# A change to a kernel

A Trainium2 kernel in raw Bass. Each change is traced through the code before it is run; then its result is given, and at the end why.

## The reference

~~~python
import numpy as np
import jax
import jax.numpy as jnp
def _softmax(x, axis=-1):
    return jax.nn.softmax(x, axis=axis)
def _gelu(x):
    return jax.nn.gelu(x, approximate=True)
def _silu(x):
    return jax.nn.silu(x)
def _sigmoid(x):
    return jax.nn.sigmoid(x)
def _layernorm(x, axis=-1, eps=1e-05):
    m = jnp.mean(x, axis=axis, keepdims=True)
    v = jnp.var(x, axis=axis, keepdims=True)
    return (x - m) / jnp.sqrt(v + eps)
def _scatter_add(tgt, idx, src, axis=0):
    return tgt.at[idx].add(src)
def _segment_sum(src, seg, n):
    return jax.ops.segment_sum(src, seg, n)
kernel_name = 'mk_adj_ffn_d1_adj_r2_10da6a'
def setup_inputs(seed: int=0):
    np.random.seed(seed)
    _w = jnp.asarray
    def _rec_inputs():
        import jax
        import jax.numpy as jnp
        _gk = jax.random.key(seed)
        x = -0.0002928 + 1 * jax.random.normal(jax.random.fold_in(_gk, 1), (128, 64, 128), jnp.float32)
        _a = jax.random.bernoulli(jax.random.fold_in(_gk, 2), 0.125, (64, 64))
        _a = jnp.logical_or(_a, jnp.swapaxes(_a, -1, -2))
        _a = jnp.logical_or(_a, jnp.eye(64, dtype=bool))
        adj = _a.astype(jnp.int32)
        return (x, adj)
    x, adj = _rec_inputs()
    def _L0_gnn_setup():
        import jax, jax.numpy as jnp
        import numpy as np
        ALPHA = 0.2
        key = jax.random.key(seed)
        k1, k2, k3, k4 = jax.random.split(key, 4)
        B, N, Din, Dout = (8, 1024, 128, 128)
        h = jax.random.normal(k1, (B, N, Din), dtype=jnp.float32)
        adj = jax.random.randint(k2, (N, N), 0, 2, dtype=jnp.int32)
        w_bound = float(np.sqrt(6.0 / (Din + Dout)))
        a_bound = float(np.sqrt(6.0 / (2 * Dout + 1)))
        W = jax.random.uniform(k3, (Din, Dout), dtype=jnp.float32, minval=-w_bound, maxval=w_bound)
        a = jax.random.uniform(k4, (2 * Dout, 1), dtype=jnp.float32, minval=-a_bound, maxval=a_bound)
        return {'h': h, 'adj': adj, 'W': W, 'a': a}
    _L0_gnn_all = _L0_gnn_setup()
    _L0_gnn_in = {k: v for k, v in _L0_gnn_all.items() if k in ('W', 'a')}
    del _L0_gnn_all
    def _L0_ffn_setup():
        import jax, jax.numpy as jnp
        import numpy as np
        B, S, D, H, E, K = (8, 4096, 128, 512, 8, 2)
        key = jax.random.key(seed)
        ks = jax.random.split(key, 7)
        s_in = 1.0 / np.sqrt(D)
        s_hid = 1.0 / np.sqrt(H)
        return {'x': jax.random.normal(ks[0], (B, S, D), dtype=jnp.float32), 'Wg': jax.random.uniform(ks[1], (E, D), jnp.float32, -s_in, s_in), 'bg': jax.random.uniform(ks[2], (E,), jnp.float32, -s_in, s_in), 'W1': jax.random.uniform(ks[3], (E, H, D), jnp.float32, -s_in, s_in), 'b1': jax.random.uniform(ks[4], (E, H), jnp.float32, -s_in, s_in), 'W2': jax.random.uniform(ks[5], (E, D, H), jnp.float32, -s_hid, s_hid), 'b2': jax.random.uniform(ks[6], (E, D), jnp.float32, -s_hid, s_hid)}
    _L0_ffn_all = _L0_ffn_setup()
    _L0_ffn_in = {k: v for k, v in _L0_ffn_all.items() if k in ('Wg', 'bg', 'W1', 'b1', 'W2', 'b2')}
    del _L0_ffn_all
    return {'x': x, 'adj': adj, 'L0_gnn_W': _L0_gnn_in['W'], 'L0_gnn_a': _L0_gnn_in['a'], 'L0_ffn_Wg': _L0_ffn_in['Wg'], 'L0_ffn_bg': _L0_ffn_in['bg'], 'L0_ffn_W1': _L0_ffn_in['W1'], 'L0_ffn_b1': _L0_ffn_in['b1'], 'L0_ffn_W2': _L0_ffn_in['W2'], 'L0_ffn_b2': _L0_ffn_in['b2']}
def reference(x, adj, L0_gnn_W, L0_gnn_a, L0_ffn_Wg, L0_ffn_bg, L0_ffn_W1, L0_ffn_b1, L0_ffn_W2, L0_ffn_b2):
    import jax
    import jax.numpy as jnp
    def _L0_gnn_ref(h, adj, W, a):
        import jax, jax.numpy as jnp
        import numpy as np
        ALPHA = 0.2
        Wh = jnp.matmul(h, W)
        D = W.shape[1]
        e_src = jnp.matmul(Wh, a[:D])
        e_dst = jnp.matmul(Wh, a[D:])
        e = e_src + jnp.swapaxes(e_dst, 1, 2)
        e = jnp.where(e > 0, e, ALPHA * e)
        mask = (adj > 0)[None, :, :]
        e = jnp.where(mask, e, -jnp.inf)
        alpha_w = jax.nn.softmax(e, axis=-1)
        h_prime = jnp.matmul(alpha_w, Wh)
        return jax.nn.elu(h_prime)
    def _L0_ffn_ref(x, Wg, bg, W1, b1, W2, b2):
        import jax, jax.numpy as jnp
        import numpy as np
        B, S, D, H, E, K = (8, 4096, 128, 512, 8, 2)
        gate_scores = jnp.einsum('bsd,ed->bse', x, Wg) + bg
        topk_scores, topk_idx = jax.lax.top_k(gate_scores, K)
        topk_probs = jax.nn.softmax(topk_scores, axis=-1)
        combine = jnp.sum(topk_probs[..., None] * jax.nn.one_hot(topk_idx, E, dtype=x.dtype), axis=-2)
        out = jnp.zeros_like(x)
        for e in range(E):
            h = jax.nn.relu(jnp.einsum('bsd,hd->bsh', x, W1[e]) + b1[e])
            y = jnp.einsum('bsh,dh->bsd', h, W2[e]) + b2[e]
            out = out + combine[..., e:e + 1] * y
        return out
    x = x + _L0_gnn_ref(_layernorm(x, axis=-1), adj, L0_gnn_W, L0_gnn_a)
    x = x + _L0_ffn_ref(_layernorm(x, axis=-1), L0_ffn_Wg, L0_ffn_bg, L0_ffn_W1, L0_ffn_b1, L0_ffn_W2, L0_ffn_b2)
    return x
_drawn_inputs = setup_inputs
def setup_inputs(seed=0):
    import zlib
    import numpy as np
    out = dict(_drawn_inputs(seed))
    spreads = {}
    factors = {'L0_ffn_b1': 4.006, 'L0_ffn_b2': 3.186}
    for name, (base, spread) in spreads.items():
        noise = np.random.default_rng([zlib.crc32(name.encode()), seed]).standard_normal(out[name].shape)
        drawn = base * np.exp(spread * noise) if base else spread * noise
        out[name] = jnp.asarray(drawn.astype(out[name].dtype))
    for name, factor in factors.items():
        out[name] = (out[name] * factor).astype(out[name].dtype)
    return out
~~~

## The kernel

This version passes the check below. Parts that the changes do not touch are left out, as marked.

~~~python
import concourse.bass as bass
from concourse import mybir
from contextlib import ExitStack
F32 = mybir.dt.float32
F32R = mybir.dt.float32r
BF16 = mybir.dt.bfloat16
I32 = mybir.dt.int32
U32 = mybir.dt.uint32
ALU = mybir.AluOpType
ACT = mybir.ActivationFunctionType
AX = mybir.AxisListType.X
P = 128
NODES = 64
TOKENS = 128 * NODES
D = 128
H = 512
E = 8
SUB = 4
GROUP = SUB * P
GROUPS = TOKENS // GROUP
HC = H // P
WEIGHT, ID = D, D + 1
ROW = D + 2
CAP = TOKENS + GROUP
EPS = 1e-5
SLOPE = 0.2
AHEAD = 4
BATCHES = [slice(0, 1), slice(1, AHEAD)]
BATCH = AHEAD - 1
FULL = TOKENS // GROUP
BUFS = 4
QUADS = 7
POOL_SUMS = 4
PE_SUMS = 7
PE_FIRST = 4
WARM_START, WARM_FIRST = 10, 8
FILL_STEP, FILL_NORM = 3, 8
SURE = 4
SURE_BLOCKS = 2 * SURE
SURE_GROUPS = 11
MOST_BLOCKS = TOKENS * 2 // GROUP + 2 * E
STAGES = 5
MASKED = -1e30
META = 4
LOADS = 4
LEAD = 2
FIRST = 1
HIGH, LOW = 14, 15
C_IDENT = 0
C_BEFORE = C_IDENT + P
C_EXPERT = C_BEFORE + P
C_BASE = C_EXPERT + 2 * SUB * E
C_TOKEN = C_BASE + SUB * E
C_PAD = C_TOKEN + 2 * SUB
C_FULL = C_PAD + SUB
C_END = C_FULL + FULL
def shape_constants(np):
    c = np.zeros((P, C_END), np.float32)
    c[:, C_IDENT:C_IDENT + P] = np.eye(P)
    c[:, C_BEFORE:C_BEFORE + P] = np.triu(np.ones((P, P)), 1)
    c[:, C_EXPERT:C_BASE] = np.tile(np.arange(E), 2 * SUB)
    c[:, C_BASE:C_TOKEN] = np.tile(np.arange(E) * CAP, SUB)
    for k in range(2):
        c[:, C_TOKEN + k * SUB:C_TOKEN + (k + 1) * SUB] = (np.arange(P)[:, None] * SUB + np.arange(SUB)[None, :]
                                                           + k * TOKENS - GROUP)
    c[:, C_PAD:C_FULL] = 2 * TOKENS + np.arange(P)[:, None] * SUB + np.arange(SUB)[None, :]
    c[:, C_FULL:C_END] = GROUP * (np.arange(FULL) + 1)
    return c
def gnn_moe_kernel(nc, x, adj, w, wt, a, wg_t, bg, w1_t, b1_t, w2_t, b2_t, consts, out):
    ctx = ExitStack()
    with ctx:
        def sb(name, shape, dt=F32):
            return ctx.enter_context(nc.sbuf_tensor(name, shape, dt))
        def sem(name):
            return ctx.enter_context(nc.semaphore(name))
        slots = nc.dram_tensor("expert_slots", [E * CAP + LEAD * GROUP, ROW], F32, kind="Internal").ap()
        moe_rows = nc.dram_tensor("moe_rows", [2 * TOKENS + 2 * GROUP, D], F32, kind="Internal").ap()
        moe_groups = moe_rows[0:2 * TOKENS, :].rearrange("(k g p s) d -> k g p (s d)", k=2, s=SUB, p=P)
        x_groups = x.rearrange("(g s p) d -> g p s d", s=SUB, p=P)
        out_groups = out.rearrange("(g s p) d -> g p s d", s=SUB, p=P)
        cst = sb("cst", [P, C_END])
        ident = cst[:, C_IDENT:C_IDENT + P]
        expert_no = cst[:, C_EXPERT:C_BASE].rearrange("p (k s e) -> p k s e", k=2, s=SUB)
        ident_b = sb("ident_b", [P, P], BF16)
        before_b = sb("before_b", [P, P], BF16)
        ones_b = sb("ones_b", [P, P], BF16)
        log_v = sb("log_v", [P, BATCH, SUB])
        root = sb("root", [P, BATCH, SUB])
        square = sb("square", [P, BATCH, SUB])
        act_scratch = sb("act_scratch", [P, 1])
        pool_scratch = sb("pool_scratch", [P, 1])
        w_sb = sb("w_sb", [P, D])
        wt_sb = sb("wt_sb", [P, D])
        a_sb = sb("a_sb", [P, 2])
        a_rep = sb("a_rep", [P, 2, P])
        w_a = sb("w_a", [P, 2, P])
        adj_i = sb("adj_i", [P, P], I32)
        mask_b = sb("mask_b", [P, SUB, P], BF16)
        wg_sb = sb("wg_sb", [P, E])
        bg_sb = sb("bg_sb", [P, E])
        b1_sb = sb("b1_sb", [P, E, HC])
# ... lines 102 to 139 left out
        rows = [sb(f"rows{q}", [P, 2, SUB, ROW]) for q in range(2)]
# ... lines 141 to 178 left out
        ys = [hrelu, hexp, u, xn1]
        ysi = [sb(f"ysi{b}", [P, SUB], I32) for b in range(BUFS)]
        def moe_in(k, g):
            free = E if k == 0 else E - 1
            home = ((w1_raw, w2_raw), (w1_hi, w1_lo, w2_hi))[k][g // free][:, g % free]
            return home.bitcast(F32) if len(home.shape) == 2 else home.bitcast(F32).rearrange("p c d -> p (c d)")
        bank = [ctx.enter_context(nc.psum_tensor(f"bank{n}", [P, 512], F32)) for n in range(8)]
# ... lines 186 to 297 left out
        ys_ok = sem("ys_ok")
# ... lines 299 to 307 left out
        scattered = [sem(f"scattered{b}") for b in range(BUFS)]
        def tiles(ap):
            return ap[:, :].rearrange("p (t j) -> p t j", t=SUB)
        def later(n):
            return not isinstance(n, int) or n > 0
        def norms(gx):
            return 2 if not isinstance(gx, int) or gx + AHEAD < GROUPS else 1
        pe_groups = range(PE_FIRST, PE_FIRST + PE_SUMS)
        sum_banks = [bank[n] for n in range(8) if n != 5]
        def by_steps(eng, step, end=GROUPS + STAGES - 1):
            def at(t):
                step(t, [t - n if 0 <= t - n < GROUPS else None for n in range(STAGES)], t % 2, t // 2)
            for t in range(end):
                at(t)
        def block_bound(eng, e):
            return eng.value_load(until_i[0:1, e:e + 1], min_val=SURE_BLOCKS + 1, max_val=MOST_BLOCKS)
        def pairs_and_rest(eng):
            eng.wait_ge(pairs_ok, 1)
            return [eng.value_load(until_i[0:1, E + n:E + n + 1], min_val=1, max_val=most) for n, most in ((0, 2 * E), (1, 2))]
        def all_sent(eng, pairs, rest):
            for b in range(2):
                eng.wait_ge(scattered[b], pairs * (16 * SUB) + 16 * SUB * QUADS)
            eng.wait_ge(scattered[2], rest * (16 * SUB) + 16 * SUB * QUADS)
            eng.wait_ge(scattered[3], 16 * SUB * (QUADS + 1))
        def load_block(eng, first_row, i):
            eng.wait_ge(xs_ps, i + FIRST)
            eng.wait_ge(meta_ok, i + FIRST)
            eng.dma_start(xs[:, :, :], slots[bass.ds(first_row, GROUP), :].rearrange("(p s) r -> p s r", s=SUB)
                          ).then_inc(xs_in, 16)
        def sure_row(i):
            return i // 2 * CAP + i % 2 * GROUP
        def rest_row(e):
            return e * CAP + (2 * GROUP if e < SURE else 0)
        block = ctx.enter_context(nc.Block())
        @block.sync
        def _(sp):
            sp.dma_start(a_sb[:, :], a).then_inc(c_a, 16)
            sp.dma_start(cst[:, :], consts).then_inc(c_cst, 16)
            sp.dma_start(x_all[:, 0, :, :], x_groups[0]).then_inc(x_in[0], 16)
            sp.dma_start(wt_sb[:, :], wt).then_inc(c_wt, 16)
            sp.wait_ge(int_zeros, 1)
            sp.dma_start(adj_i[0:NODES, 0:NODES], adj).then_inc(c_adj0, 16)
            sp.dma_start(adj_i[NODES:P, NODES:P], adj).then_inc(c_adj1, 16)
            sp.dma_start(w_sb[:, :], w).then_inc(c_w, 16)
            sp.dma_start(x_all[:, 1, :, :], x_groups[1]).then_inc(x_in[1], 16)
            sp.dma_start(wg_sb[:, :], wg_t).then_inc(c_wg, 16)
            sp.dma_start(bg_sb[:, :], bg.partition_broadcast(P)).then_inc(c_bg, 16)
            for g in range(2, LOADS):
                sp.dma_start(x_all[:, g, :, :], x_groups[g]).then_inc(x_in[g], 16)
            with sp.Fori(1, GROUPS // LOADS) as m:
                for n in range(LOADS):
                    sp.wait_ge(x_in[n], 16 * m)
                    sp.dma_start(x_all[:, bass.ds(LOADS * m + n, 1), :, :],
                                 x_groups[bass.ds(LOADS * m + n, 1)].rearrange("g p s d -> p g s d")).then_inc(x_in[n], 16)
            sp.dma_start(w1_raw[:, :, :], w1_t).then_inc(c_w1, 16)
            sp.dma_start(w2_raw[:, :, :, :], w2_t).then_inc(c_w2, 16)
            sp.dma_start(b1_sb[:, :, :], b1_t).then_inc(c_b1, 16)
            sp.dma_start(b2_sb[:, :], b2_t).then_inc(c_b2, 16)
            def pass_on(m, q):
                g = 2 * m + q
                xn2_due, sent, passed = [v if isinstance(v, int) else nc.snap(v) for v in
                                         (SUB * g + SUB, 16 * 2 * SUB * m, 32 * g)]
                sp.wait_ge(xn2_ok, xn2_due)
                if later(m):
                    sp.wait_ge(rows_out[q], sent)
                if later(g):
                    sp.wait_ge(rowx_ok, passed)
                for k in range(2):
                    sp.dma_start(rows[q][:, k, :, 0:D], xn2[q][:, :, :]).then_inc(rowx_ok, 16)
            for q in range(2):
                pass_on(0, q)
# ... lines 379 to 405 left out
            def read_plane(k, g):
                sp.dma_start(moe_in(k, g), moe_groups[k, g]).then_inc((moe_got, moe_got1)[k][g], 16)
# ... lines 408 to 418 left out
        def _(pool):
# ... lines 420 to 423 left out
            nc.gpsimd.tensor_copy(pad_rows[:, 0, :, ID].bitcast(I32), cst[:, C_PAD:C_FULL]).then_inc(pads_ok, 1)
            nc.gpsimd.tensor_scalar(pad_rows[:, 1, :, ID].bitcast(I32), cst[:, C_PAD:C_FULL], float(GROUP), None, ALU.add).then_inc(pads_ok, 1)
            pool.wait_ge(pads_ok, 2)
            for n in range(LOADS):
# ... lines 428 to 432 left out
            def step(t, groups, q, m):
                gr = groups[4]
                if gr is not None:
                    pool.wait_ge(slot_ok, gr + 1)
                    pool.wait_ge(rowx_ok, 32 * (gr + 1))
                    pool.sem_inc(stood, 1)
                    for k in range(2):
                        for j in range(SUB):
                            nc.gpsimd.indirect_dma_start(
                                out=slots, out_offset=bass.IndirectOffsetOnAxis(
                                    ap=slot_i[q][:, k * SUB + j:k * SUB + j + 1], axis=0),
                                in_=rows[q][:, k, j, :], in_offset=None).then_inc(rows_out[q], 16)
            by_steps(pool, step)
            def send_rows(i, b, landings=()):
                pool.wait_ge(ys_ok, i + (FIRST + 2))
                pool.sem_inc(stood, 1)
                for t in range(SUB):
                    if t == SUB // 2 and landings:
                        for of, sent in landings:
                            pool.wait_ge(scattered[of], sent * (16 * SUB))
                        pool.sem_inc(landed, 1)
                    nc.gpsimd.indirect_dma_start(
                        out=moe_rows, out_offset=bass.IndirectOffsetOnAxis(ap=ysi[b][:, t:t + 1], axis=0),
                        in_=ys[b][:, t, :], in_offset=None).then_inc(scattered[b], 16)
            def pool_sum(g):
                pool.wait_ge(moe_got[g], 16)
                x2 = x_all[:, g, :, :].rearrange("p s d -> p (s d)")
                nc.gpsimd.tensor_tensor(x2, x2, moe_in(0, g), ALU.add).then_inc(pool_sum_ok, 1)
            with pool.Fori(0, QUADS) as m:
                for b in range(BUFS):
                    send_rows(BUFS * m + b, b)
            for b in range(BUFS - 1):
                pool.wait_ge(scattered[b], QUADS * (16 * SUB))
            pool.sem_inc(landed, BUFS * QUADS - 1)
            pairs, rest = pairs_and_rest(pool)
            with pool.Fori(0, pairs) as n:
                send_rows(2 * n + BUFS * QUADS, 0, ((3, QUADS), (1, n + QUADS)))
                send_rows(2 * n + (BUFS * QUADS + 1), 1, ((0, n + (QUADS + 1)),))
            with pool.Fori(0, rest) as r:
                send_rows(2 * pairs + r + BUFS * QUADS, 2, ((1, pairs + QUADS), (2, r + QUADS)))
            send_rows(2 * pairs + rest + BUFS * QUADS, 3)
            pool.wait_ge(scattered[2], (rest + QUADS) * (16 * SUB))
            pool.sem_inc(landed, 1)
            pool_sum(GROUPS - POOL_SUMS)
            pool.wait_ge(scattered[3], (QUADS + 1) * (16 * SUB))
            pool.sem_inc(landed, 1)
            for g in range(GROUPS - POOL_SUMS + 1, GROUPS):
                pool_sum(g)
        @block.scalar
        def _(act):
            nc.scalar.preload_act_table_set("natural_log_exp_and_others")
            act.wait_ge(c_cst, 16)
            nc.scalar.copy(act_scratch[:, :], cst[:, 0:1]).then_inc(yb_ok, FIRST)
            def high_halves(e):
                act.wait_ge(c_w1, 16)
                act.wait_ge(c_w2, 16)
                nc.scalar.copy(w1_hi[:, bass.ds(e, 1), :].rearrange("p e h -> p (e h)"),
                               w1_raw[:, bass.ds(e, 1), :].rearrange("p e h -> p (e h)"))
                nc.scalar.copy(w2_hi[:, bass.ds(e, 1), :, :].rearrange("p e c d -> p (e c d)"),
                               w2_raw[:, bass.ds(e, 1), :, :].rearrange("p e c d -> p (e c d)")).then_inc(hi_ok, 1)
            act.wait_ge(wa_ps, 1)
            nc.scalar.copy(w_a[:, :, :], ps_setup[:, 0:2 * P].rearrange("p (k j) -> p k j", k=2)).then_inc(wa_ok, 1)
            def first_root(b):
                n = BATCHES[b].stop - BATCHES[b].start
                act.wait_ge(var1_ok, b + 1)
                if b > 0:
                    act.wait_ge(rstd1_ok, b)
                nc.scalar.activation(log_v[:, 0:n, :], var1[:, BATCHES[b], :], ACT.Ln).then_inc(log1_ok, 1)
                act.wait_ge(log1_ok, b + 1)
                nc.scalar.activation(root[:, 0:n, :], log_v[:, 0:n, :], ACT.Exp, scale=-0.5).then_inc(root1_ok, 1)
            def gap_exp(gl):
                act.wait_ge(gap_ok, gl + 1)
                nc.scalar.activation(gap_e[:, :], gap[:, :], ACT.Exp).then_inc(gape_ok, 1)
            def softmax_exp(g1):
                act.wait_ge(neg_ok, g1 + 1)
                if later(g1):
                    act.wait_ge(prob_ps, g1)
                for j in range(SUB):
                    nc.scalar.activation(prob[:, j, :], score[:, j, :], ACT.Exp, bias=neg_max[:, j:j + 1],
                                         accum_out=psum_row[:, j:j + 1]).then_inc(exp_ok, 1)
            def turned_prob(g1):
                act.wait_ge(prob_ps, g1 + 1)
                if later(g1):
                    act.wait_ge(av_ps, g1)
                nc.scalar.copy(prob_t[:, :, :], tiles(ps_tp)).then_inc(prob_t_ok, 1)
            def second_root(gx):
                act.wait_ge(var2_ok, gx + 1)
                n = norms(gx)
                nc.scalar.activation(log2_v[:, 0:n, :], var2[:, 0:n, :], ACT.Ln).then_inc(log2_ok, 1)
                act.wait_ge(log2_ok, gx + 1)
                nc.scalar.activation(root2[:, 0:n, :], log2_v[:, 0:n, :], ACT.Exp, scale=-0.5).then_inc(root2_ok, 1)
            def elu_relu(g1):
                act.wait_ge(av_ps, g1 + 1)
                act.wait_ge(inv_ok, g1 + 1)
                if later(g1):
                    act.wait_ge(u_ok, g1)
                for j in range(SUB):
                    last = nc.scalar.activation(hrelu[:, j, :], tiles(ps_av)[:, j, :], ACT.Relu, scale=inv_sum[:, j:j + 1])
                last.then_inc(hrelu_ok, 1)
            def elu_exp(g1):
                for j in range(SUB):
                    last = nc.scalar.activation(hexp[:, j, :], tiles(ps_av)[:, j, :], ACT.Exp, scale=inv_sum[:, j:j + 1])
                last.then_inc(hexp_ok, 1)
            def second_norm(gx, q):
                act.wait_ge(shift_ok, gx + 1)
                if later(gx - 1):
                    act.wait_ge(rowx_ok, 32 * (gx - 1))
                for j in range(SUB):
                    nc.scalar.activation(xn2[q][:, j, :], x_all[:, bass.ds(gx, 1), j, :].rearrange("p g d -> p (g d)"), ACT.Identity, bias=shift[:, j:j + 1],
                                         scale=rstds[:, bass.ds(gx, 1), 0, j]).then_inc(xn2_ok, 1)
            def turned_norm(gx):
                act.wait_ge(xn2_ps, gx + 1)
                if later(gx):
                    act.wait_ge(gate_ps, gx)
                nc.scalar.copy(xn2_t[:, :], ps_t3[:, :]).then_inc(xn2_t_ok, 1)
# ... lines 548 to 583 left out
            def round_x(i):
                act.wait_ge(xs_ps, i + FIRST + 1)
                nc.scalar.copy(xh[:, :], ps_x[:, :]).then_inc(xh_ok, 1)
            def hidden(i, e, c):
                act.wait_ge(h_ps, HC * i + (c + 1))
                nc.scalar.activation(hr[c], ps_h[c][:, :], ACT.Relu, bias=b1_sb[:, e, c:c + 1]
                                     ).then_inc(r_ok, 1)
                if c % 2:
                    nc.scalar.activation(hh[:, c, :], ps_h[c][:, :], ACT.Relu, bias=b1_sb[:, e, c:c + 1]
                                         ).then_inc(hh_odd_ok, 1)
            def result(i, e):
                act.wait_ge(y_ps, i + 1)
                nc.scalar.activation(yb[:, :], ps_y[:, :], ACT.Identity, bias=b2_sb[:, e:e + 1]
                                     ).then_inc(yb_ok, 1)
# ... lines 598 to 632 left out
            def pad(e):
                n = act.value_load(count_i[0:1, e:e + 1], min_val=0, max_val=TOKENS)
                act.dma_start(slots[bass.ds(n + e * CAP, GROUP), :].rearrange("(p s) r -> p s r", s=SUB),
                              pad_rows[:, e % 2, :, :]).then_inc(pads_out, 16)
# ... lines 637 to 667 left out
            for g in range(GROUPS):
                act.wait_ge(final_ok, g + 1)
                act.dma_start(out_groups[g], x_all[:, g, :, :]).then_inc(out_ok, 16)
            act.wait_ge(out_ok, 16 * GROUPS)
        @block.vector
        def _(dve):
# ... lines 674 to 677 left out
            nc.vector.memset(floor[:, SURE:E], 0.0)
            nc.vector.memset(ones8[:, :], 1.0).then_inc(meta_ok, FIRST)
            nc.vector.memset(yb[:, :], 0.0).then_inc(ys_ok, FIRST + 1)
            nc.vector.memset(meta[:, :, :, :], 0.0)
            nc.vector.memset(count_f[:, 0, :], 0.0).then_inc(start_ok, 1)
# ... lines 683 to 698 left out
            def first_stats(b):
# ... lines 700 to 709 left out
                dve.wait_ge(aggr1_ok, b + 1)
                nc.vector.tensor_scalar(var1[:, BATCHES[b], :], mv1[:, BATCHES[b], :, 1], EPS, None, ALU.add).then_inc(var1_ok, 1)
            def first_rstd(b):
                n = BATCHES[b].stop - BATCHES[b].start
                dve.wait_ge(root1_ok, b + 1)
                nc.vector.tensor_tensor(square[:, 0:n, :], root[:, 0:n, :], root[:, 0:n, :], ALU.mult).then_inc(square1_ok, 1)
                dve.wait_ge(square1_ok, 2 * b + 1)
                nc.vector.scalar_tensor_tensor(square[:, 0:n, :], square[:, 0:n, :], -0.5, var1[:, BATCHES[b], :], ALU.mult, ALU.mult
                                               ).then_inc(square1_ok, 1)
                dve.wait_ge(square1_ok, 2 * b + 2)
                nc.vector.scalar_tensor_tensor(rstd1[:, BATCHES[b], :], square[:, 0:n, :], 1.5, root[:, 0:n, :], ALU.add, ALU.mult
                                               ).then_inc(rstd1_ok, 1)
            def add_counts(gr):
# ... lines 723 to 725 left out
                nc.vector.tensor_tensor(rank[:, :, :], ps_rank.rearrange("p (t e) -> p t e", t=SUB),
                                        base[:, :, :], ALU.add).then_inc(rank_ok, 1)
                nc.vector.tensor_tensor(count_f[:, bass.ds(gr + 1, 1), :].rearrange("p g e -> p (g e)"), ps_count,
                                        count_f[:, bass.ds(gr, 1), :].rearrange("p g e -> p (g e)"), ALU.add
# ... lines 730 to 734 left out
            def add_bases(gr):
                dve.wait_ge(rank_ok, gr + 1)
                nc.vector.tensor_tensor(slot_p[:, :, :, :], chosen[:, :, :, :],
                                        rank[:, None, :, :].to_broadcast([P, 2, SUB, E]), ALU.mult
                                        ).then_inc(slotp_ok, 1)
                dve.wait_ge(count_ok, gr + 1)
                nc.vector.tensor_tensor(base[:, :, :], count_f[:, bass.ds(gr + 1, 1), :].to_broadcast([P, SUB, E]),
                                        cst[:, C_BASE:C_TOKEN].rearrange("p (t e) -> p t e", t=SUB), ALU.add
                                        ).then_inc(base_ok, 1)
            def write_slots(gr, q, m):
                dve.wait_ge(slotp_ok, gr + 1)
                if later(m - 2):
                    dve.wait_ge(rows_out[q], 16 * 2 * SUB * (m - 2))
                with nc.allow_low_precision(reason="one term of a sum is a slot's number, the others are zero"):
                    nc.vector.tensor_reduce(slot_i[q][:, :], slot_p[:, :, :, :].rearrange("p k t e -> p (k t) e"),
                                            AX, ALU.add).then_inc(slot_ok, 1)
            def elu_sum(gx):
                dve.wait_ge(hrelu_ok, gx + 1)
                dve.wait_ge(hexp_ok, gx + 1)
                nc.vector.scalar_tensor_tensor(u[:, :, :], hrelu[:, :, :], 1.0, hexp[:, :, :], ALU.add, ALU.min
                                               ).then_inc(u_ok, 1)
            def residual(gx):
                dve.wait_ge(u_ok, gx + 1)
                nc.vector.scalar_tensor_tensor(x_all[:, bass.ds(gx, 1), :, :].rearrange("p g s d -> p (g s) d"),
                                               u[:, :, :], -1.0,
                                               x_all[:, bass.ds(gx, 1), :, :].rearrange("p g s d -> p (g s) d"),
                                               ALU.add, ALU.add).then_inc(x2_ok, 1)
            def second_stats(gx):
                dve.wait_ge(x2_ok, gx + 1)
                dve.sem_inc(met, 1)
                for j in range(SUB):
                    last = nc.vector.bn_stats(bn2[:, j, :], x_all[:, bass.ds(gx, 1), j, :].rearrange("p g d -> p (g d)"))
                last.then_inc(stats2_ok, 1)
            def next_tokens(gl):
                if later(gl):
                    dve.wait_ge(rowid_ok, gl)
                    dve.wait_ge(token_ok, gl)
                nc.vector.tensor_scalar(token_f[:, :, :], token_f[:, :, :], float(GROUP), None, ALU.add).then_inc(token_ok, 1)
            def second_var(gx):
                dve.wait_ge(stats2_ok, gx + 1)
# ... lines 775 to 789 left out
            def choose(gl):
# ... lines 791 to 794 left out
                nc.vector.tensor_tensor(logit[:, :, :], gate.rearrange("p (t e) -> p t e", t=SUB),
                                        bg_sb[:, None, :].to_broadcast([P, SUB, E]), ALU.add).then_inc(logit_ok, 1)
                dve.wait_ge(logit_ok, gl + 1)
                dve.sem_inc(met, 1)
# ... lines 799 to 815 left out
            def choose_both(gl):
                dve.wait_ge(chosen_ok, gl + 1)
                if later(gl):
                    dve.wait_ge(rank_ps, gl)
                nc.vector.tensor_tensor(chosen_b[:, :, :], chosen[:, 0, :, :], chosen[:, 1, :, :], ALU.add
                                        ).then_inc(chosenb_ok, 1)
            def newton_1(gx):
                dve.wait_ge(root2_ok, gx + 1)
                n = norms(gx)
                nc.vector.tensor_tensor(square2[:, 0:n, :], root2[:, 0:n, :], root2[:, 0:n, :], ALU.mult).then_inc(square2_ok, 1)
            def newton_2(gx):
                n = norms(gx)
                dve.wait_ge(square2_ok, 2 * gx + 1)
                nc.vector.scalar_tensor_tensor(square2[:, 0:n, :], square2[:, 0:n, :], -0.5, var2[:, 0:n, :], ALU.mult, ALU.mult
                                               ).then_inc(square2_ok, 1)
            def newton_3(gx):
                n = norms(gx)
                dve.wait_ge(square2_ok, 2 * gx + 2)
                if later(gx):
                    dve.wait_ge(xn2_ok, SUB * gx)
                nc.vector.scalar_tensor_tensor(rstds[:, bass.ds(gx, 1), 0:n, :].rearrange("p g k s -> p (g k) s"), square2[:, 0:n, :],
                                               1.5, root2[:, 0:n, :], ALU.add, ALU.mult).then_inc(rstd2_ok, 1)
            def second_shift(gx):
                dve.wait_ge(rstd2_ok, gx + 1)
                nc.vector.scalar_tensor_tensor(shift[:, :], mv2[:, :, 0], -1.0,
                                               rstds[:, bass.ds(gx, 1), 0, :].rearrange("p g s -> p (g s)"), ALU.mult, ALU.mult
                                               ).then_inc(shift_ok, 1)
            def gap_sum(gl):
                dve.wait_ge(gape_ok, gl + 1)
                nc.vector.tensor_scalar(gap_1[:, :], gap_e[:, :], 1.0, None, ALU.add).then_inc(gap1_ok, 1)
            def first_weight(gl, q, m):
                if later(m + (q - 2)):
                    dve.wait_ge(rows_out[1 - q], 16 * 2 * SUB * (m + (q - 2)))
                dve.wait_ge(gap1_ok, gl + 1)
                nc.vector.reciprocal(rows[1 - q][:, 0, :, WEIGHT], gap_1[:, :]).then_inc(p1_ok, 1)
            def second_weight(gl, q):
                dve.wait_ge(p1_ok, gl + 1)
                nc.vector.tensor_tensor(rows[1 - q][:, 1, :, WEIGHT], gap_e[:, :], rows[1 - q][:, 0, :, WEIGHT], ALU.mult
                                        ).then_inc(p2_ok, 1)
            def row_ids(gl, q):
                dve.wait_ge(token_ok, gl + 1)
                dve.wait_ge(above_ok, gl + 1)
                nc.vector.scalar_tensor_tensor(rows[1 - q][:, 0, :, ID].bitcast(I32), above[:, :], float(TOKENS), token_f[:, 0, :],
                                               ALU.mult, ALU.add)
                nc.vector.scalar_tensor_tensor(rows[1 - q][:, 1, :, ID].bitcast(I32), above[:, :], -float(TOKENS), token_f[:, 1, :],
                                               ALU.mult, ALU.add).then_inc(rowid_ok, 1)
            def step(t, groups, q, m):
                g0, g1, gx, gl, gr = groups
# ... lines 864 to 936 left out
            def low_halves(e):
                dve.wait_ge(hi_ok, e + 1)
                for lo, raw, hi in ((w1_lo[:, bass.ds(e, 1), :], w1_raw[:, bass.ds(e, 1), :], w1_hi[:, bass.ds(e, 1), :]),
                                    (w2_lo[:, bass.ds(e, 1), :, :], w2_raw[:, bass.ds(e, 1), :, :],
                                     w2_hi[:, bass.ds(e, 1), :, :])):
                    flat = "p e h -> p (e h)" if raw is not None and len(raw.shape) == 3 else "p e c d -> p (e c d)"
                    last = nc.vector.tensor_tensor(lo.rearrange(flat), raw.rearrange(flat), hi.rearrange(flat).bitcast(F32),
                                                   ALU.subtract)
                last.then_inc(lo_ok, 1)
            def low_x(i):
                dve.wait_ge(xh_ok, i + 1)
                nc.vector.tensor_tensor(xl[:, :], ps_x[:, :], xh[:, :].bitcast(F32), ALU.subtract).then_inc(xl_ok, 1)
            def keep_meta(i):
                dve.wait_ge(xs_in, 16 * (i + 1))
                nc.vector.tensor_copy(meta[:, bass.ds(i & (META - 1), 1), :, :].rearrange("p n t k -> p (n t) k"),
                                      xs[:, :, WEIGHT:ROW]).then_inc(meta_ok, 1)
            def weigh(i, b, sent):
                kept = (i + META) & (META - 1)
                dve.wait_ge(meta_ok, i + FIRST + 1)
                dve.wait_ge(yt_ps, i + 2)
                if later(sent):
                    dve.wait_ge(scattered[b], sent * (16 * SUB))
                nc.vector.tensor_tensor(ys[b][:, :, :], tiles(ps_yt), meta[:, bass.ds(kept, 1), :, 0].rearrange("p n t -> p (n t)")
                                        [:, :, None].to_broadcast([P, SUB, D]), ALU.mult)
                nc.vector.tensor_copy(ysi[b][:, :], meta[:, bass.ds(kept, 1), :, 1].rearrange("p n t -> p (n t)").bitcast(I32)
                                      ).then_inc(ys_ok, 1)
            def halve(i, c):
                if c % 2 == 0:
                    dve.wait_ge(r_ok, HC * i + (c + 1))
                    nc.vector.tensor_copy(hh[:, c, :], hr[c]).then_inc(hh_even_ok, 1)
                if c == 0:
                    keep_meta(i + 1)
                if c % 2 == 0:
                    dve.wait_ge(hh_even_ok, HC // 2 * i + (c // 2 + 1))
                else:
                    dve.wait_ge(hh_odd_ok, HC // 2 * i + (c // 2 + 1))
                nc.vector.tensor_tensor(hl[:, c, :], hr[c], hh[:, c, :].bitcast(F32), ALU.subtract
                                        ).then_inc(hl_ok, 1)
            def turn(i, b, sent):
                dve.wait_ge(ys_ok, i + 1 + FIRST)
                for c in range(HC):
                    halve(i + 1, c)
                low_x(i + 2)
                weigh(i, b, sent)
            def block_table():
                dve.wait_ge(count_ok, GROUPS)
                nc.vector.tensor_scalar(blocks_i[:, :], count_f[:, GROUPS, :], 0.5 * GROUP - 0.5, 1.0 / GROUP, ALU.add, ALU.mult
                                        ).then_inc(blocks_ok, 1)
                nc.vector.tensor_copy(count_i[:, :], count_f[:, GROUPS, :])
                dve.wait_ge(blocks_ok, 1)
                nc.vector.tensor_tensor(blocks_r[:, :], blocks_i[:, :], sure[:, :], ALU.subtract).then_inc(blocks_ok, 1)
                dve.wait_ge(blocks_ok, 2)
                nc.vector.tensor_scalar(blocks_m[:, :], blocks_r[:, :], 1.0, None, ALU.max).then_inc(blocks_ok, 1)
                dve.wait_ge(blocks_ok, 3)
                nc.vector.tensor_tensor_scan(until_f[:, :], ones8[:, :], blocks_m[:, :], float(SURE_BLOCKS), ALU.mult, ALU.add).then_inc(blocks_ok, 1)
                dve.wait_ge(blocks_ok, 4)
                nc.vector.tensor_copy(until_i[:, 0:E], until_f[:, :]).then_inc(table_ok, 1)
            def drain():
                t = GROUPS + 1
                q, m = t % 2, t // 2
                last = GROUPS - 1
                add_counts(last - 2)
                add_bases(last - 2)
                write_slots(last - 2, q, m)
                keep_meta(0)
                low_x(0)
                elu_sum(last)
                residual(last)
                second_stats(last)
                next_tokens(last - 1)
                second_var(last)
                halve(0, 0)
                choose(last - 1)
                choose_both(last - 1)
                halve(0, 1)
                newton_1(last)
                newton_2(last)
# ... lines 1014 to 1018 left out
                row_ids(last - 1, q)
                halve(0, 2)
                add_counts(last - 1)
                add_bases(last - 1)
                write_slots(last - 1, 1 - q, (t + 1) // 2)
                halve(0, 3)
                low_x(1)
                next_tokens(last)
# ... lines 1027 to 1034 left out
                halve(1, 3)
                low_x(2)
                weigh(0, 0, 0)
                first_weight(last, 1 - q, (t + 1) // 2)
                second_weight(last, 1 - q)
# ... lines 1040 to 1043 left out
            drain()
            for b in range(1, BUFS):
                if b > 1:
                    low_halves(b)
                turn(b, b, 0)
            nc.vector.tensor_scalar(until_i[:, E:E + 1], until_f[:, E - 1:E], 0.5, 0.75 - FULL, ALU.mult, ALU.add
                                    ).then_inc(blocks_ok, 1)
            dve.wait_ge(blocks_ok, 5)
            nc.vector.tensor_copy(pairs_f[:, :], until_i[:, E:E + 1]).then_inc(blocks_ok, 1)
            dve.wait_ge(blocks_ok, 6)
            nc.vector.scalar_tensor_tensor(blocks_f[:, 0:1], pairs_f[:, :], -2.0, until_f[:, E - 1:E], ALU.mult, ALU.add
                                           ).then_inc(blocks_ok, 1)
            dve.wait_ge(blocks_ok, 7)
            nc.vector.tensor_scalar(until_i[:, E + 1:E + 2], blocks_f[:, 0:1], float(BUFS * QUADS + 1), None, ALU.subtract
                                    ).then_inc(pairs_ok, 1)
            nc.vector.tensor_scalar(late_f[:, :, :], count_f[:, 2:GROUPS:2, E - 2:E], float(GROUP - 1), 1.0 / GROUP, ALU.add, ALU.mult
                                    ).then_inc(late_ok, 1)
            dve.wait_ge(late_ok, 1)
            nc.vector.tensor_scalar(late_i[:, :, :], late_f[:, :, :], 0.5 - 0.5 / GROUP, None, ALU.subtract).then_inc(late_ok, 1)
            dve.wait_ge(late_ok, 2)
            nc.vector.tensor_copy(late_f[:, :, :], late_i[:, :, :]).then_inc(late_ok, 1)
            dve.wait_ge(late_ok, 3)
            nc.vector.tensor_tensor(late_i[:, :, :], late_f[:, :, :], until_f[:, None, E - 3:E - 1].to_broadcast([P, GROUPS // 2 - 1, 2]), ALU.add
                                    ).then_inc(late_ok, 1)
            with dve.Fori(1, BUFS + 1) as m:
                for b in range(BUFS):
                    turn(BUFS * m + b, b, m)
                low_halves(m + 3)
            with dve.Fori(BUFS + 1, QUADS) as m:
                for b in range(BUFS):
                    turn(BUFS * m + b, b, m)
            pairs, rest = pairs_and_rest(dve)
            with dve.Fori(0, pairs) as n:
                for b in range(2):
                    turn(2 * n + (BUFS * QUADS + b), b, n + QUADS)
            with dve.Fori(0, rest) as r:
                turn(2 * pairs + r + BUFS * QUADS, 2, r + QUADS)
            def low_sum(g):
                dve.wait_ge(moe_got[g], 16)
                x2 = x_all[:, g, :, :].rearrange("p s d -> p (s d)")
                nc.vector.tensor_tensor(x2, x2, moe_in(0, g), ALU.add).then_inc(sum_ok, 1)
            for g in range(PE_FIRST):
                low_sum(g)
            weigh(2 * pairs + rest + BUFS * QUADS, 3, QUADS)
            for g in range(PE_FIRST + PE_SUMS, GROUPS - POOL_SUMS):
                low_sum(g)
            for g in range(GROUPS):
                dve.wait_ge(moe_got1[g], 16)
                x2 = x_all[:, g, :, :].rearrange("p s d -> p (s d)")
                low = x2
                if g in pe_groups:
                    dve.wait_ge(pe_sum_ok, g - PE_FIRST + 1)
                    low = sum_banks[g - PE_FIRST][:, :]
                elif g >= GROUPS - POOL_SUMS:
                    dve.wait_ge(pool_sum_ok, g - (GROUPS - POOL_SUMS) + 1)
                else:
                    dve.wait_ge(sum_ok, GROUPS - POOL_SUMS - PE_SUMS)
                nc.vector.tensor_tensor(x2, low, moe_in(1, g), ALU.add).then_inc(final_ok, 1)
        @block.tensor
        def _(pe):
            def warm(n):
                for _ in range(n):
                    nc.tensor.matmul(tiles(ps_tp), ones_b[:, :], ones_b[:, None, :].to_broadcast([P, SUB, P]), start=True, stop=True)
            pe.wait_ge(ones_ok, 1)
            warm(WARM_START)
            pe.wait_ge(c_cst, 16)
            pe.wait_ge(c_wt, 16)
            pe.wait_ge(a_rep_ok, 1)
            nc.tensor.matmul(ps_setup[:, 0:P], wt_sb[:, :], a_rep[:, 0, :], start=True, stop=True).then_inc(xs_ps, FIRST)
            nc.tensor.matmul(ps_setup[:, P:2 * P], wt_sb[:, :], a_rep[:, 1, :], start=True, stop=True).then_inc(wa_ps, 1)
            warm(WARM_FIRST)
            def fill(tile, n):
                for _ in range(n):
                    nc.tensor.matmul(tiles(tile), ident_b[:, :], mask_b[:, :, :], start=True, stop=True)
            def prob_turns(g1):
                if later(g1):
                    pe.wait_ge(prob_t_ok, g1)
                fill(ps_tp, FILL_STEP)
                for j in range(SUB):
                    pe.wait_ge(exp_ok, SUB * g1 + (j + 1))
                    last = nc.tensor.transpose(tiles(ps_tp)[:, j, :], prob[:, j, :], ident)
                last.then_inc(prob_ps, 1)
            def attend(g1):
                pe.wait_ge(prob_t_ok, g1 + 1)
                pe.wait_ge(wh_ok, g1 + 1)
                if later(g1):
                    pe.wait_ge(hexp_ok, g1)
                for j in range(SUB):
                    last = nc.tensor.matmul(tiles(ps_av)[:, j, :], prob_t[:, j, :], wh[:, j, :], start=True, stop=True)
                last.then_inc(av_ps, 1)
            def rank(gl):
                pe.wait_ge(chosenb_ok, gl + 1)
                if later(gl):
                    pe.wait_ge(count_ok, gl)
                nc.tensor.matmul(ps_rank, before_b[:, :], chosen_b[:, :, :], start=True, stop=False)
                for j in range(SUB - 1):
                    nc.tensor.matmul(ps_rank[:, (j + 1) * E:SUB * E].rearrange("p (t e) -> p t e", e=E), ones_b[:, :],
                                     chosen_b[:, j:j + 1, :].to_broadcast([P, SUB - 1 - j, E]), start=False, stop=False)
                for j in range(SUB):
                    last = nc.tensor.matmul(ps_count, ones_b[:, :], chosen_b[:, j, :], start=False, stop=j == SUB - 1)
                last.then_inc(rank_ps, 1)
            def norm_turns(gx, q):
                for j in range(SUB):
                    pe.wait_ge(xn2_ok, SUB * gx + (j + 1))
                    last = nc.tensor.transpose(tiles(ps_t3)[:, j, :], xn2[q][:, j, :], ident)
                last.then_inc(xn2_ps, 1)
            def gates(gx, tile):
                pe.wait_ge(xn2_t_ok, gx + 1)
                if later(gx):
                    pe.wait_ge(logit_ok, gx)
                else:
                    pe.wait_ge(c_wg, 16)
                for j in range(SUB):
                    last = nc.tensor.matmul(tile[:, j * E:(j + 1) * E], xn2_t[:, j * P:(j + 1) * P], wg_sb[:, :],
                                            start=True, stop=True)
                last.then_inc(gate_ps, 1)
# ... lines 1160 to 1202 left out
            def transpose_x(i):
                pe.wait_ge(xs_in, 16 * (i + 1))
                for t in range(SUB):
                    last = nc.tensor.transpose(ps_x[:, t * P:(t + 1) * P], xs[:, t, 0:D], ident)
                last.then_inc(xs_ps, 1)
            def transpose_y(i):
                pe.wait_ge(yb_ok, i + (FIRST + 1))
                pe.wait_ge(ys_ok, i + (1 + FIRST))
                for t in range(SUB):
                    last = nc.tensor.transpose(ps_yt[:, t * D:(t + 1) * D], yb[:, t * P:(t + 1) * P], ident)
                last.then_inc(yt_ps, 1)
            def hidden(i, e, c):
                chunk = slice(c * P, (c + 1) * P)
                if c == 0:
                    pe.wait_ge(xh_ok, i + 1)
                nc.tensor.matmul(ps_h[c][:, :], w1_hi[:, e, chunk], xh[:, :], start=True, stop=False)
                nc.tensor.matmul(ps_h[c][:, :], w1_lo[:, e, chunk], xh[:, :], start=False, stop=False)
                if c == 0:
                    pe.wait_ge(xl_ok, i + 1)
                nc.tensor.matmul(ps_h[c][:, :], w1_hi[:, e, chunk], xl[:, :], start=False, stop=True
                                 ).then_inc(h_ps, 1)
            def result(i, e, c):
                if c % 2 == 0:
                    pe.wait_ge(hh_even_ok, HC // 2 * i + (c // 2 + 1))
                else:
                    pe.wait_ge(hh_odd_ok, HC // 2 * i + (c // 2 + 1))
                nc.tensor.matmul(ps_y[:, :], w2_hi[:, e, c, :], hh[:, c, :], start=c == 0, stop=False)
                nc.tensor.matmul(ps_y[:, :], w2_lo[:, e, c, :], hh[:, c, :], start=False, stop=False)
                pe.wait_ge(hl_ok, HC * i + (c + 1))
                last = nc.tensor.matmul(ps_y[:, :], w2_hi[:, e, c, :], hl[:, c, :], start=False, stop=c == HC - 1)
                if c == HC - 1:
                    last.then_inc(y_ps, 1)
            def expert_block(i, e):
                for c in range(HC):
                    hidden(i, e, c)
                transpose_x(i + 1)
                transpose_y(i - 1)
                for c in range(HC):
                    result(i, e, c)
# ... lines 1242 to 1284 left out
            for e in range(E):
                bounds.append(block_bound(pe, e))
                pe.wait_ge(lo_ok, e + 1)
                with pe.Fori(bounds[e], bounds[e + 1]) as i:
                    expert_block(i, e)
            transpose_y(bounds[E] - 1)
            pe.wait_ge(xh_ok, bounds[E] + 1)
            pe.wait_ge(xl_ok, bounds[E] + 1)
            for g in pe_groups:
                tile = sum_banks[g - PE_FIRST][:, :]
                pe.wait_ge(moe_got[g], 16)
                nc.tensor.matmul(tile, ident, x_all[:, g, :, :].rearrange("p s d -> p (s d)"), start=True, stop=False)
                nc.tensor.matmul(tile, ident, moe_in(0, g), start=False, stop=True).then_inc(pe_sum_ok, 1)
def kernel(x, adj, L0_gnn_W, L0_gnn_a, L0_ffn_Wg, L0_ffn_bg, L0_ffn_W1, L0_ffn_b1, L0_ffn_W2, L0_ffn_b2):
    import numpy as np
    import concourse.bacc as bacc
    from concourse.bass_utils import run_bass_kernel_spmd
    def laid(v):
        return np.ascontiguousarray(v)
    w1, w2 = np.asarray(L0_ffn_W1), np.asarray(L0_ffn_W2)
    arrays = {
        "x": laid(np.asarray(x).reshape(TOKENS, D)),
        "adj": laid(np.asarray(adj)),
        "w": laid(np.asarray(L0_gnn_W)),
        "wt": laid(np.asarray(L0_gnn_W).T),
        "a": laid(np.asarray(L0_gnn_a).reshape(2, D).T),
        "wg_t": laid(np.asarray(L0_ffn_Wg).T),
        "bg": laid(np.asarray(L0_ffn_bg)),
        "w1_t": laid(w1.transpose(2, 0, 1)),
        "b1_t": laid(np.asarray(L0_ffn_b1).reshape(E, HC, P).transpose(2, 0, 1)),
        "w2_t": laid(w2.reshape(E, D, HC, P).transpose(3, 0, 2, 1)),
        "b2_t": laid(np.asarray(L0_ffn_b2).T),
        "consts": shape_constants(np),
    }
    nc = bacc.Bacc("TRN2", target_bir_lowering=False, num_devices=1)
    aps = {n: nc.dram_tensor(n, v.shape, mybir.dt.from_np(v.dtype), kind="ExternalInput").ap() for n, v in arrays.items()}
    out = nc.dram_tensor("out", (TOKENS, D), F32, kind="ExternalOutput").ap()
    gnn_moe_kernel(nc, **aps, out=out)
    r = run_bass_kernel_spmd(nc, [arrays], core_ids=[0])
    return r.results[0]["out"].reshape(128, NODES, D)
~~~

## The check

Each version is built for the chip and then run in the instruction-level simulator with its race detector on. The run must end, and the outputs must be finite and agree with the reference within bounds. A version can fail by a data race, a semaphore race, a deadlock, NaN or inf, wrong values, a read of memory that it has not written, or a refusal by the build. The simulator fills memory that was never written with NaN and refuses most reads of bytes that still belong to an earlier tile.

## Change 1, to the kernel above

~~~diff
--- before.py
+++ after.py
@@ -453,7 +453,7 @@
                         pool.sem_inc(landed, 1)
                     nc.gpsimd.indirect_dma_start(
                         out=moe_rows, out_offset=bass.IndirectOffsetOnAxis(ap=ysi[b][:, t:t + 1], axis=0),
-                        in_=ys[b][:, t, :], in_offset=None).then_inc(scattered[b], 16)
+                        in_=ys[b][:, t, :], in_offset=None, compute_op=ALU.add).then_inc(scattered[b], 16)
             def pool_sum(g):
                 pool.wait_ge(moe_got[g], 16)
                 x2 = x_all[:, g, :, :].rearrange("p s d -> p (s d)")
~~~

### Trace

1. The diff has one hunk, in `send_rows` on the Pool queue. The `indirect_dma_start` from `ys[b][:, t, :]` to `moe_rows`, indexed by `ysi[b][:, t:t + 1]`, gains `compute_op=ALU.add`. It touches the DRAM tensor `moe_rows`, the buffers `ys[b]` and `ysi[b]`, and semaphore `scattered[b]`. Shapes, indices and increments stay as they are.

2. Is the operand legal? The queue is `nc.gpsimd`, so descriptors come from SWDGE. The Trainium skill's DMA page ties accumulation during a DMA to that path and speaks of an indirect scatter with accumulate-add. Source and destination are both F32, so no cast is mixed in. The source row has D = 128 elements and `moe_rows` has D columns. Nothing printed makes the builder refuse it.

3. Do the semaphore counts move? Each block issues SUB = 4 scatters of +16, so `scattered[b]` gains 64 per use. Block 0 waits `ys_ok >= 3`: the yb memset gives FIRST + 1 = 2 and `weigh(0, 0, 0)` gives 1. In the middle, block 12 (m = 3, b = 0) waits `ys_ok >= 15`, which is 2 plus 13 weighs. The last block uses b = 3, and `scattered[3]` ends at 8 * 64 = 512, which equals `16 * SUB * (QUADS + 1)`. All counts are as before, so no deadlock comes from here.

4. Do the reuse waits still protect the source? `weigh` waits `scattered[b] >= sent * 64` before it rewrites `ys[b]` and `ysi[b]`. At block 4 (b = 0, sent = 1) that is 64, the full count of block 0's scatters. An accumulate reads the source no later than that completion, so the source side is closed.

5. What does the destination side now do? A plain scatter only writes its rows. An accumulate reads the destination element and writes back destination plus source. Every row whose result is used therefore needs a value before its first scatter, so the question is who writes it.

6. `moe_rows` is made with `nc.dram_tensor("moe_rows", [2 * TOKENS + 2 * GROUP, D], F32, kind="Internal")`: 17408 rows, no initial contents. Printed uses are `moe_groups`, read by `read_plane`, and the `out=moe_rows` in `send_rows`. The Pool, sync, scalar and vector lines that are printed contain no zeroing of it. The printed `pad` writes `slots`, and the memsets write SBUF (`floor`, `ones8`, `yb`, `meta`, `count_f`). Omitted stretches cannot be inspected, but the kernel as printed needs no initialisation, since plain writes cover rows 0 to 16383.

7. Row numbers show how often a row is hit. `token_f` starts at `p * 4 + s + k * TOKENS - GROUP` and gains 512 per group, so in group 0, partition 0, s = 0, choice 0 is 0 and choice 1 is 8192. `row_ids` adds or subtracts TOKENS by `above`, which moves a row between planes. Each token's two rows thus get one id each; in the last group, token 8191 has 8191 and 16383. A real row receives exactly one scatter, so there is no earlier landing that could supply its old value.

8. First trip by value: block 0, t = 0, sends a finite `ys[0][:, 0, :]` to never-written rows. The simulator's fill there is NaN, and NaN + y = NaN. Block 12 and the final block meet fresh real rows in the same way.

9. Do these rows reach the output? `read_plane` brings a plane into `moe_in(k, g)`. `low_sum`, `pool_sum` and the PE path add plane 0 to `x_all`, and the final `tensor_tensor` adds `moe_in(1, g)`. Then `out_groups[g]` is stored, so every group of the output depends on both planes.

10. Could a race be met first? Within one DMA the real ids are unique. Padding rows have ids from 2 * TOKENS on and repeat for experts of equal parity; those are write conflicts already in the plain version, whose orderings are the `scattered` waits. The accumulate adds a read of the same bytes by the same instruction, so an overlapping pair that was unordered would already have been a write-write conflict. This remains a lesser possibility.

11. Ranking: the NaN is certain on every schedule from the first scatter, unless an unseen line zeroes `moe_rows`. A label of unwritten-memory read is the nearest alternative, since the cause is an unwritten destination; with a NaN fill the symptom is NaN in the accumulated data. Forecast: the version fails with NaN.

Verdict before the run: it produces NaN or inf (chance of passing: 4 in 100).

### Result

The version produced NaN or inf.

~~~text
NonfiniteError: moe_rows has 65536 nan elements, 100%
~~~

## Trying a fix

Steps 6 and 8 found it: no printed line writes `moe_rows` before `compute_op=ALU.add` reads it. The message's 65536 elements, 100% nan, match one `moe_groups[k, g]` plane, 128 * 512, as `read_plane` fetches it. The repair must zero all 17408 rows, ordered before the first scatter.

~~~diff
--- before.py
+++ after.py
@@ -67,5 +67,5 @@
     c[:, C_FULL:C_END] = GROUP * (np.arange(FULL) + 1)
     return c
-def gnn_moe_kernel(nc, x, adj, w, wt, a, wg_t, bg, w1_t, b1_t, w2_t, b2_t, consts, out):
+def gnn_moe_kernel(nc, x, adj, w, wt, a, wg_t, bg, w1_t, b1_t, w2_t, b2_t, consts, blank_rows, out):
     ctx = ExitStack()
     with ctx:
@@ -364,4 +364,8 @@
             sp.dma_start(b1_sb[:, :, :], b1_t).then_inc(c_b1, 16)
             sp.dma_start(b2_sb[:, :], b2_t).then_inc(c_b2, 16)
+            sp.wait_ge(c_wt, 16)
+            for k in range(2):
+                sp.dma_start(moe_rows[k * CAP:(k + 1) * CAP, :].rearrange("(p r) d -> p (r d)", p=P),
+                             blank_rows.rearrange("(p r) d -> p (r d)", p=P)).then_inc(c_wt, 16)
             def pass_on(m, q):
                 g = 2 * m + q
@@ -459,4 +463,5 @@
                 x2 = x_all[:, g, :, :].rearrange("p s d -> p (s d)")
                 nc.gpsimd.tensor_tensor(x2, x2, moe_in(0, g), ALU.add).then_inc(pool_sum_ok, 1)
+            pool.wait_ge(c_wt, 48)
             with pool.Fori(0, QUADS) as m:
                 for b in range(BUFS):
@@ -1316,4 +1321,5 @@
         "b2_t": laid(np.asarray(L0_ffn_b2).T),
         "consts": shape_constants(np),
+        "blank_rows": np.zeros((CAP, D), np.float32),
     }
     nc = bacc.Bacc("TRN2", target_bir_lowering=False, num_devices=1)
~~~

Two copies of CAP = 8704 zero rows cover all 2 * CAP = 17408 rows, padding included. `c_wt` goes from 16 to 48, and Pool waits for 48 before any scatter; the wait for 16 on SP orders the new increments after the one that other waits count. No buffer or semaphore is added. A left-out use of `c_wt`, the extra input, and a hidden race on repeated padding rows remain as risks, smaller than the likelihood of a pass. Chance of passing: 79 in 100.

The patched version passed the check.

The run confirms that zeroing `moe_rows` ahead of Pool's wait for `c_wt` at 48 removes the fault with `compute_op=ALU.add` kept, so the patch cures it; the patched version was not run on a chip. That no left-out use of `c_wt` conflicts was a guess; the check found no conflict. The patch adds order: SP waits for `c_wt` before it issues the two copies, and every scatter into `moe_rows` waits for both of them. The try's "must zero all 17408 rows" says more than is shown: `moe_groups` covers only the first 2 * TOKENS = 16384 rows, so no printed line reads a result from the padding rows, and a patch that leaves them unwritten was not run.

## Why change 1 failed

An accumulating DMA reads its destination and writes it later, as the Trainium skill's page "DMA: Bandwidth & Descriptors" says, so each destination row whose result is used needs a value first. Before the change the plain scatters only overwrote their rows, and no starting value was needed. A chip would be harmed too (not run): whatever the DRAM held would be added to the expert results.

The trace in hindsight. The forecast was right, by the right cause; steps 5 to 8 decided it. Step 6 rested partly on left-out lines, and the message settles that none gave the rows of the reported plane a value. Step 10's lesser doubt is answered as well: the patched version keeps the accumulate and passes with the race detector on.

To carry over. When a scatter or other DMA changes from overwriting to accumulating, find who gives each destination row whose result is used its starting value before the first landing; the coverage that the former plain writes gave does not provide one once they accumulate.
